# A change to a kernel

A Trainium2 kernel in raw Bass. Each change is traced through the code before it is run; then its result is given, and at the end why.

## The inputs

From the reference program:

~~~python
kernel_name = 'mk_adaln_attn_ffn_d1_seqx_r8_e28fe4'
~~~

The reference program's inputs, by name, type and shape:

~~~text
x: float32 [8, 128, 512]
itok_B_3_7: int32 [8]
itok_B_0_23: int32 [8]
L0_cond_weight: float32 [8, 512, 512]
L0_attn_wq: float32 [512, 512]
L0_attn_wk: float32 [128, 512]
L0_attn_wv: float32 [128, 512]
L0_attn_wo: float32 [512, 512]
L0_cond2_W: float32 [512, 512]
L0_cond2_b: float32 [512]
L0_cond2_lora_As: float32 [32, 512, 16]
L0_cond2_lora_Bs: float32 [32, 16, 512]
L0_ffn_gate_q: int32 [1376, 512]
L0_ffn_gate_scale: float32 [1376]
L0_ffn_gate_A: float32 [512, 32]
L0_ffn_gate_B: float32 [32, 1376]
L0_ffn_up_q: int32 [1376, 512]
L0_ffn_up_scale: float32 [1376]
L0_ffn_up_A: float32 [512, 32]
L0_ffn_up_B: float32 [32, 1376]
L0_ffn_down_q: int32 [512, 1376]
L0_ffn_down_scale: float32 [512]
L0_ffn_down_A: float32 [1376, 32]
L0_ffn_down_B: float32 [32, 512]
~~~

## The kernel

This version passes the check below. Parts that the changes do not touch are left out, as marked.

~~~python
from contextlib import ExitStack
import concourse.bass as bass
from concourse import mybir
ALU = mybir.AluOpType
ACT = mybir.ActivationFunctionType
AX_X = mybir.AxisListType.X
F32 = mybir.dt.float32
F32R = mybir.dt.float32r
BF16 = mybir.dt.bfloat16
I32 = mybir.dt.int32
P = 128
H = 512
KB = H // P
B, S = 8, 128
HALVES = 2
NB = B // HALVES
T = NB * S
NH, NKV, HD = 32, 8, 16
GROUPS = NH // NKV
PAIRS = NKV // 2
QK_SCALE = HD ** -0.5
ADAPTERS, SLOTS, R2 = 8, 32, 16
R = 32
I_TILES = 11
IP = I_TILES * P
PROJ = 6
Q_ZERO, Q_STEP, LR_SCALE, LORA_SCALE = 7.5, 0.005, 0.02, 2.0
D_CHUNKS = (I_TILES + 1) // 2
W_CHUNKS = I_TILES + D_CHUNKS
U_CHUNKS = W_CHUNKS - I_TILES % 2
PROJ_BANK = (4, 5, 6, 7, 0, 2)
ROT = 1 + GROUPS
S_BANK = (4, 5, 3)
ST_BANK = (6, 7)
LATE = D_CHUNKS - 3
ORDER = [x for s in range(8 * NB) for x in [("scores", s)] + ([("max", s // 8 - 1)] if s > 8 and s % 8 == 1 else [])]
ORDER.append(("max", NB - 1))
LEAD = 14
ON = NB - 1 + GROUPS
ST_ORDER = [0, 2, 4, 6, 1, 3, 5, 7]
MASKED = -1e30
REC = 0
KSEL_AT = (2, 4)
EVACUATE_AT = 3
NORMALISE_AT = 1
SPLIT_AT = 2
SHIFT_AT = 6
RECIPROCALS_AT = (28, 29, 30, 31)
VALUES_AT = (0, 2)
WARM = (8, 12, 12, 3, 2, 10)
def adaln_attn_ffn(nc, xT, ids, cond_w, proj_w, wo_w, c2_w, c2_b, c2_A, c2_B, gu_q, dn_q, scales,
                   gA, uA, gB, uB, dA, dB, rope_tab, causal, eye, key_rows, head_cols, out):
    with ExitStack() as ctx:
        def sb(name, shape, dt):
            return ctx.enter_context(nc.sbuf_tensor(name, shape, dt))
        def sem(name):
            return ctx.enter_context(nc.semaphore(name))
        bank = [ctx.enter_context(nc.psum_tensor(f"bank{k}", [P, T], F32)) for k in range(8)]
        projw = sb("projw", [P, 2, KB, PROJ * P], F32R)
        wow = sb("wow", [P, 2, KB, H], F32R)
        guA = sb("guA", [P, 2, KB, 4, R], F32R)
        guB = sb("guB", [P, 2, IP], F32R)
        dnA = sb("dnA", [P, I_TILES, 4, R], F32R)
        dnB = sb("dnB", [P, H], F32R)
        headsel = sb("headsel", [NH, NKV, P], F32R)
        rope = sb("rope", [P, 2, S], F32)
        maskq = sb("maskq", [P, NB * S], BF16)
        eyef = sb("eyef", [P, P], F32)
        eyeb = sb("eyeb", [P, P], BF16)
        keyrow = sb("keyrow", [P, 4], F32)
        headcol = sb("headcol", [NH, GROUPS], F32)
        headrow = sb("headrow", [NH, NKV], F32)
        ones2 = sb("ones2", [P, 2, 32], F32)
        scale = sb("scale", [P, 2 * I_TILES + KB], F32)
        bias2 = sb("bias2", [P, KB], F32)
        ids_sb = sb("ids_sb", [1, 2 * B], I32)
        xres = sb("xres", [P, KB, T], F32)
        with nc.sbuf_tensor("qlm0", [P, GROUPS, T], F32R) as qlm0:
            pass
        stage = sb("stage", [P, 4, 1024], F32)
        wf = sb("wf", [P, 2, 1024], F32R)
        vpad = sb("vpad", [P, NB, NKV, 32], F32)
        slots = sb("slots", [P, 8, T], F32)
        nrm = sb("nrm", [P, 2, T], F32)
        pv = sb("pv", [P, T], F32)
        khi = sb("khi", [P, 2, T], F32R)
        mx = sb("mx", [P, 2, NKV, GROUPS], F32)
        loraA = sb("loraA", [P, NB, KB, R2], F32)
        loraB = sb("loraB", [P, H], F32)
        lorah = sb("lorah", [P, T], F32)
        xc = sb("xc", [P, 2, KB, T], F32R)
        with nc.sbuf_tensor("rawp", [P, KB, PROJ * P], F32) as raw_proj:
            pass
        arena = sb("arena", [P, 3 * 4096], F32R)
        att = xc
        qhh = arena[:, 0:4096].rearrange("p (t j n) -> p t j n", t=2, j=GROUPS)
        x1 = arena[:, 0:4096].rearrange("p (a k n) -> p a k n", a=2, k=KB)
        khl = arena[:, 4096:8192].rearrange("p (g n) -> p g n", g=NKV)
        ksel = arena[:, 8192:12288].rearrange("p (g n) -> p g n", g=NKV)
        xb = arena[:, 4096:8192].rearrange("p (a k n) -> p a k n", a=2, k=KB)
        w2 = arena[:, 8192:12288].rearrange("p (a k n) -> p a k n", a=2, k=KB)
        z = arena[:, 11264:12288].rearrange("p (w n) -> p w n", w=2)
        xcf = xc[:, :, :, :].rearrange("p a k n -> p (a k n)")
        stage_flat = stage[:, :, :].rearrange("p a n -> p (a n)")
        slots_flat = slots[:, :, :].rearrange("p a n -> p (a n)")
        adapter = [stage_flat[:, 0:2048], stage_flat[:, 2048:4096], slots_flat[:, 2048:4096], slots_flat[:, 0:2048]]
        raw_w2 = stage_flat[:, 0:2048].rearrange("p (k n) -> p k n", k=KB)
        raw_wo = stage_flat[:, 2048:4096].rearrange("p (k n) -> p k n", k=KB)
        raw_B = stage_flat[:, 2048:2048 + IP]
        raw_dB = stage_flat[:, 2048 + IP:2048 + IP + H]
        raw_dA = stage_flat[:, 2048 + IP:2048 + IP + I_TILES * R].rearrange("p (n r) -> p n r", r=R)
        raw_guA = stage_flat[:, 2048:3072].rearrange("p (w k c r) -> p w k c r", w=2, k=KB, c=4)
        U_SLOT = (2, 3, 6, 7)
        R_SLOT = (2, 4, 5, 6, 7)
        kdup = (slots[:, 3, :], nrm[:, 1, :])
        qlm = (qlm0[:, :, :], wf[:, :, :].rearrange("p a n -> p (a n)").rearrange("p (j n) -> p j n", j=GROUPS))
        def hid(n, part):
            if n < 4:
                return xcf[:, 1024 * n + 512 * part:1024 * n + 512 * part + 512]
            at = (1024 * (n - 4) if n < 8 else 8192 + 1024 * (n - 8)) + 512 * part
            return arena[:, at:at + 512]
        def f(ap):
            return ap.bitcast(F32)
        def wi(m):
            return (m + 2) % 4
        wi_uses = [len([m for m in range(W_CHUNKS) if wi(m) == s]) for s in range(4)]
        def wait_convert(eng, i, m):
            s = wi(m)
            eng.wait_ge(s_wi[s], 16 * (i * wi_uses[s] + m // 4 + 1))
            if 2 <= m < I_TILES + 2:
                eng.wait_ge(s_gu, i * I_TILES + m - 1)
            elif m >= I_TILES + 2:
                eng.wait_ge(s_dn, i * D_CHUNKS + m - I_TILES - 1)
        s_wi = [sem(f"s_wi{n}") for n in range(4)]
        s_gu = sem("s_gu")
        s_dn = sem("s_dn")
        s_wc = [sem(f"s_wc{n}") for n in range(NB)]
        s_x = [sem(f"s_xin{n}") for n in range(NB)]
        s_ids = sem("s_ids")
        s_rawp = [sem(f"s_rawp{n}") for n in range(KB)]
        s_condb = sem("s_condb")
        s_w2raw = sem("s_w2raw")
        s_raw = [sem(f"s_raw{n}") for n in range(4)]
        s_c2 = sem("s_c2")
        s_zeros = sem("s_zeros")
        s_la = sem("s_la")
        s_lb = sem("s_lb")
        s_reshi = sem("s_reshi")
        s_reslo = sem("s_reslo")
        s_wolo = sem("s_wolo")
        s_w2lo = sem("s_w2lo")
        s_w2hi = sem("s_w2hi")
        s_wf = sem("s_wf")
        s_wfu = sem("s_wfu")
        s_hlo = sem("s_hlo")
        s_t = sem("s_t")
        s_y = sem("s_y")
        s_out = [sem(f"s_out{n}") for n in range(HALVES)]
        s_const = sem("s_const")
        s_projhi = sem("s_projhi")
        s_cond = sem("s_cond")
        s_xchi = sem("s_xchi")
        s_rope = sem("s_rope")
        s_kdup = [sem(f"s_kdup{n}") for n in range(2)]
        s_km = sem("s_km")
        s_sel = sem("s_sel")
        s_ksel = [sem(f"s_ksel{n}") for n in range(2)]
        s_ksin = sem("s_ksin")
        s_krope = sem("s_krope")
        s_projlo = sem("s_projlo")
        s_qhi = sem("s_qhi")
        s_proj = sem("s_proj")
        s_vT = sem("s_vT")
        s_on = sem("s_on")
        s_onlast = sem("s_onlast")
        s_ahi = sem("s_ahi")
        s_ST = sem("s_ST")
        s_pused = sem("s_pused")
        s_exp = sem("s_exp")
        s_x1 = sem("s_x1")
        s_x1hi = sem("s_x1hi")
        s_xbhi = sem("s_xbhi")
        s_g = sem("s_g")
        s_th = sem("s_th")
        s_h = sem("s_h")
        s_hhi = sem("s_hhi")
        s_h1 = sem("s_h1")
        s_tgu = sem("s_tgu")
        s_sw = sem("s_sw")
        s_sin = sem("s_sin")
        s_cos = sem("s_cos")
        s_alo = sem("s_alo")
        s_p = sem("s_p")
        s_x1lo = sem("s_x1lo")
        s_init = sem("s_init")
        s_headrow = sem("s_headrow")
        s_xclo = sem("s_xclo")
        s_khi = sem("s_khi")
        s_klo = sem("s_klo")
        s_qlo = sem("s_qlo")
        s_S = sem("s_S")
        s_max = sem("s_max")
        s_mT = sem("s_mT")
        s_shift = sem("s_shift")
        s_shift2 = sem("s_shift2")
        s_pv = sem("s_pv")
        s_rec = sem("s_rec")
        s_vtr = sem("s_vtr")
        s_v = sem("s_v")
        s_wo = sem("s_wo")
        s_lh = sem("s_lh")
        s_lhs = sem("s_lhs")
        s_xblo = sem("s_xblo")
        s_zp = sem("s_zp")
        s_zhi = sem("s_zhi")
        s_z = sem("s_z")
        s_u = sem("s_u")
        s_dl = sem("s_dl")
        s_dno = sem("s_dno")
        block = ctx.enter_context(nc.Block())
        @block.sync
        def _(sp):
            def load_adapter(i, b):
                a = sp.value_load(ids_sb[0:1, i * NB + b:i * NB + b + 1], min_val=0, max_val=ADAPTERS - 1)
                sp.dma_start(adapter[b], cond_w[bass.ds(a, 1)].rearrange("a p n -> p (a n)")).then_inc(s_wc[b], 16)
            def load_x(i):
                for b in range(NB):
                    sp.dma_start(xres[:, :, S * b:S * b + S], xT[i, :, :, S * b:S * b + S]).then_inc(s_x[b], 16)
            load_x(0)
            sp.dma_start(ids_sb[:, :], ids).then_inc(s_ids, 16)
            sp.wait_ge(s_ids, 16)
            for i in range(HALVES):
                if i == 0:
                    for b in range(NB):
                        load_adapter(0, b)
                    for k in range(KB):
                        sp.dma_start(raw_proj[:, k, :], proj_w[:, PROJ * P * k:PROJ * P * (k + 1)]).then_inc(s_rawp[k], 16)
                if i == 0:
                    sp.wait_ge(s_condb, 2)
                    sp.dma_start(stage_flat[:, 2048:4096], wo_w).then_inc(s_raw[0], 16)
                sp.wait_ge(s_krope, i + 1)
                for t in range(2):
                    for r in range(2):
                        sp.dma_start(kdup[t][64 * r:64 * r + 64, :],
                                     slots[64 * t:64 * t + 64, 2, :]).then_inc(s_kdup[t], 16)
                if i:
                    sp.wait_ge(s_c2, i * KB)
                sp.wait_ge(s_zeros, 4)
                for b in range(NB):
                    a = sp.value_load(ids_sb[0:1, B + i * NB + b:B + i * NB + b + 1], min_val=0, max_val=SLOTS - 1)
                    sp.dma_start(loraA[:, b, :, :].rearrange("p k r -> p (k r)"),
                                 c2_A[bass.ds(a, 1)].rearrange("a p n -> p (a n)")).then_inc(s_la, 16)
                    sp.dma_start(loraB[32 * b:32 * b + R2, :],
                                 c2_B[bass.ds(a, 1)].rearrange("a r n -> r (a n)")).then_inc(s_lb, 16)
                def load_w2():
                    sp.wait_ge(s_ST, (i + 1) * 8 * NB)
                    sp.dma_start(stage_flat[:, 0:2048], c2_w).then_inc(s_w2raw, 16)
                if i:
                    load_w2()
                else:
                    for r, parts in enumerate([[(0, gB), (IP, dB)], [(0, uB), (IP, dA)], [(0, gA), (512, uA)]]):
                        sp.wait_ge(s_reshi, (1, 3, 7)[r])
                        if r:
                            sp.wait_ge(s_reslo, 2 * r)
                        else:
                            sp.wait_ge(s_wolo, 1)
                        for at, src in parts:
                            sp.dma_start(stage_flat[:, 2048 + at:2048 + at + src.shape[1]],
                                         src).then_inc(s_raw[r + 1], 16)
                        if r == 0:
                            load_w2()
                    sp.wait_ge(s_reshi, 8)
                    sp.wait_ge(s_reslo, 5)
                for m in range(W_CHUNKS):
                    s = wi(m)
                    if m < 2:
                        sp.wait_ge(s_condb, i * (NB - 1) + 2)
                    elif m < 4:
                        sp.wait_ge(s_w2lo, i * KB + KB)
                        sp.wait_ge(s_w2hi, i * KB + KB)
                    else:
                        sp.wait_ge(s_wf, i * W_CHUNKS + m - 3)
                        sp.wait_ge(s_wfu, i * U_CHUNKS + m - 3)
                    n = 512 if m == W_CHUNKS - 1 and I_TILES % 2 else 1024
                    src = gu_q[m] if m < I_TILES else dn_q[m - I_TILES, :, 0:n]
                    sp.dma_start(stage[:, s, 0:n].bitcast(I32), src).then_inc(s_wi[s], 16)
                if i + 1 < HALVES:
                    sp.wait_ge(s_wf, (i + 1) * W_CHUNKS)
                    sp.wait_ge(s_wfu, (i + 1) * U_CHUNKS)
                    load_adapter(i + 1, 0)
                    load_adapter(i + 1, 1)
                    sp.wait_ge(s_hlo, (i + 1) * I_TILES)
                    sp.wait_ge(s_t, (i + 1) * KB)
                    load_x(i + 1)
                    load_adapter(i + 1, 2)
                for k in range(KB):
                    sp.wait_ge(s_y, i * KB + k + 1)
                    sp.dma_start(out[i, :, k], slots[:, k, :]).then_inc(s_out[i], 16)
                if i + 1 < HALVES:
                    sp.wait_ge(s_out[i], KB * 16)
                    load_adapter(i + 1, 3)
            for i in range(HALVES):
                sp.wait_ge(s_out[i], KB * 16)
        @block.scalar
        def _(act):
            for dst, src in ((rope[:, :, :], rope_tab), (maskq[:, :], causal), (eyef[:, :], eye),
                             (keyrow[:, :], key_rows), (headcol[:, :], head_cols), (scale[:, :], scales),
                             (bias2[:, :], c2_b)):
                act.dma_start(dst, src).then_inc(s_const, 16)
            def project_hi(k):
                act.wait_ge(s_rawp[k], 16)
                nc.scalar.activation(projw[:, 0, k, :], raw_proj[:, k, :], ACT.Copy).then_inc(s_projhi, 1)
            def resident_hi(r):
                act.wait_ge(s_raw[r], 16 if r == 0 else 32)
                if r == 0:
                    nc.scalar.activation(wow[:, 0, :, :], raw_wo, ACT.Copy).then_inc(s_reshi, 1)
                elif r == 1:
                    nc.scalar.activation(guB[:, 0, :], raw_B, ACT.Copy).then_inc(s_reshi, 1)
                    nc.scalar.activation(dnB[:, :], raw_dB, ACT.Copy).then_inc(s_reshi, 1)
                elif r == 2:
                    nc.scalar.activation(guB[:, 1, :], raw_B, ACT.Copy).then_inc(s_reshi, 1)
                    for c in (0, 1, 3):
                        nc.scalar.activation(dnA[:, :, c, :], raw_dA, ACT.Copy).then_inc(s_reshi, 1)
                else:
                    nc.scalar.activation(guA[:, :, :, :, :], raw_guA, ACT.Copy).then_inc(s_reshi, 1)
            for i in range(HALVES):
                if i == 0:
                    project_hi(0)
                for k in range(KB):
                    act.wait_ge(s_cond, i * KB + k + 1)
                    nc.scalar.activation(xc[:, 0, k, :], bank[k][:, :], ACT.Copy).then_inc(s_xchi, 1)
                if i == 0:
                    for k in range(1, KB):
                        project_hi(k)
                    resident_hi(0)
                    act.wait_ge(s_const, 16 * 7)
                def k_hi(t):
                    act.wait_ge(s_kdup[t], 32 * (i + 1))
                    nc.scalar.activation(khi[64:128, t, :], kdup[t][64:128, :], ACT.Copy).then_inc(s_khi, 1)
                def k_masked(t):
                    act.wait_ge(s_klo, i * 2 + t + 1)
                    for g in range(4):
                        nc.scalar.activation(khl[:, 4 * t + g, :], kdup[t], ACT.Copy,
                                             scale=keyrow[:, g:g + 1]).then_inc(s_km, 1)
                def q_hi(j):
                    act.wait_ge(s_rope, i * GROUPS + j + 1)
                    if i == 0 and j == 0:
                        act.wait_ge(s_projlo, KB)
                    for t in range(2):
                        for r in (t, 1 - t):
                            nc.scalar.activation(qhh[64 * r:64 * r + 64, t, j, :], slots[64 * t:64 * t + 64, 4 + j, :],
                                                 ACT.Copy).then_inc(s_qhi, 1)
                k_hi(0)
                k_hi(1)
                k_masked(0)
                q_hi(0)
                k_masked(1)
                act.wait_ge(s_proj, i * PROJ + PROJ)
                nc.scalar.activation(nrm[:, 0, :], bank[PROJ_BANK[-1]][:, :], ACT.Copy).then_inc(s_vT, 1)
                for j in range(1, GROUPS):
                    q_hi(j)
                def copy_shift(b):
                    act.wait_ge(s_shift, i * NB + b + 1)
                    nc.scalar.activation(qlm[1][64:64 + NH, :, S * b:S * b + S],
                                         f(qlm[0][64:64 + NH, :, S * b:S * b + S]), ACT.Copy).then_inc(s_shift2, 1)
                def evacuate(b):
                    act.wait_ge(s_pused, i * 8 + 2 * b + 2)
                    if b:
                        act.wait_ge(s_on, i * (NB - 1) + b)
                    nc.scalar.activation(pv[:, :], bank[0][:, :], ACT.Copy).then_inc(s_pv, 1)
                def attention_hi(b):
                    act.wait_ge(s_on, i * (NB - 1) + b + 1)
                    nc.scalar.activation(att[:, 0, :, S * b:S * b + S],
                                         nrm[:, b % 2, :].rearrange("p (j n) -> p j n", j=GROUPS),
                                         ACT.Copy).then_inc(s_ahi, 1)
# ... lines 376 to 400 left out
                for k in range(KB):
                    act.wait_ge(s_x1, i * KB + k + 1)
                    nc.scalar.activation(x1[:, 0, k, :], xres[:, k, :], ACT.Copy).then_inc(s_x1hi, 1)
                if i == 0:
                    resident_hi(2)
                    resident_hi(3)
                def convert(m):
                    if m == W_CHUNKS - 1 and I_TILES % 2:
                        return
                    wait_convert(act, i, m)
                    nc.scalar.activation(wf[:, m % 2, 512:1024], stage[:, wi(m), 512:1024].bitcast(I32), ACT.Copy,
                                         bias=-Q_ZERO).then_inc(s_wfu, 1)
# ... lines 413 to 418 left out
                def tanh(n):
                    act.wait_ge(s_g, i * I_TILES + n + 1)
                    nc.scalar.activation(slots[:, 4 + n % 2, :], slots[:, n % 2, :], ACT.Tanh,
                                         scale=0.5).then_inc(s_th, 1)
                def hidden_hi(n):
                    act.wait_ge(s_h, i * I_TILES + n + 1)
                    nc.scalar.activation(hid(n, 0), slots[:, U_SLOT[n % 4], :], ACT.Copy).then_inc(s_hhi, 1)
                for n in range(I_TILES):
                    gate, up = bank[4 * (n % 2)], bank[4 * (n % 2) + 1]
                    convert(n + 2)
                    act.wait_ge(s_gu, i * I_TILES + n + 1)
                    if n >= 2:
                        act.wait_ge(s_h1, i * I_TILES + n - 1)
                    nc.scalar.activation(slots[:, n % 2, :], gate[:, :], ACT.Copy,
                                         scale=scale[:, n:n + 1]).then_inc(s_tgu, 1)
                    if n >= 4:
                        act.wait_ge(s_hlo, i * I_TILES + n - 3)
                    nc.scalar.activation(slots[:, U_SLOT[n % 4], :], up[:, :], ACT.Copy,
                                         scale=scale[:, I_TILES + n:I_TILES + n + 1]).then_inc(s_tgu, 1)
# ... lines 438 to 447 left out
        def _(pool):
# ... lines 449 to 457 left out
            nc.gpsimd.tensor_tensor(wow[:, 1, :, :], raw_wo, f(wow[:, 0, :, :]), ALU.subtract).then_inc(s_wolo, 1)
            for i in range(HALVES):
                def rotate(t):
                    x, sw = slots[:, R_SLOT[t], :], slots[:, t % 2, :]
                    pool.wait_ge(s_sw, i * ROT + t + 1)
                    sw3 = sw.rearrange("p (b n) -> p b n", b=NB)
                    sin = rope[:, 1:2, :].broadcast_to([P, NB, S])
                    nc.gpsimd.tensor_tensor(sw3, sw3, sin, ALU.mult).then_inc(s_sin, 1)
                    pool.wait_ge(s_sin, i * GROUPS + t)
                    pool.wait_ge(s_cos, i * ROT + t + 1)
                    nc.gpsimd.tensor_tensor(x, x, sw, ALU.add).then_inc(s_rope, 1)
# ... lines 469 to 480 left out
                def normalise(b):
                    pool.wait_ge(s_pv, i * (NB - 1) + b + 1)
                    pool.wait_ge(s_rec, i * 16 + 4 * b + 4)
                    nc.gpsimd.tensor_tensor(nrm[:, b % 2, :], pv[:, :], nrm[:, b % 2, :], ALU.mult).then_inc(s_on, 1)
                def attention_lo(b):
                    pool.wait_ge(s_ahi, i * ON + b + 1)
                    nc.gpsimd.tensor_tensor(att[:, 1, :, S * b:S * b + S],
                                            nrm[:, b % 2, :].rearrange("p (j n) -> p j n", j=GROUPS),
                                            f(att[:, 0, :, S * b:S * b + S]), ALU.subtract).then_inc(s_alo, 1)
# ... lines 490 to 511 left out
                for k in range(KB):
                    pool.wait_ge(s_x1hi, i * KB + k + 1)
                    nc.gpsimd.tensor_tensor(x1[:, 1, k, :], xres[:, k, :], f(x1[:, 0, k, :]),
                                            ALU.subtract).then_inc(s_x1lo, 1)
                for n in range(I_TILES):
                    pool.wait_ge(s_hhi, i * I_TILES + n + 1)
                    nc.gpsimd.tensor_tensor(hid(n, 1), slots[:, U_SLOT[n % 4], :], f(hid(n, 0)),
                                            ALU.subtract).then_inc(s_hlo, 1)
        @block.vector
        def _(dve):
# ... lines 522 to 529 left out
            def resident_lo(r):
                sub = nc.vector.tensor_tensor
                dve.wait_ge(s_reshi, (1, 3, 7, 8)[r])
                if r == 3:
                    sub(guA[:, :, :, 2, :], raw_guA[:, :, :, 2, :], f(guA[:, :, :, 0, :]),
                        ALU.subtract).then_inc(s_reslo, 1)
                    return
                sub(guB[96:128, r - 1, :], raw_B[96:128], f(guB[96:128, r - 1, :]), ALU.subtract).then_inc(s_reslo, 1)
                if r == 1:
                    sub(dnB[96:128, :], raw_dB[96:128], f(dnB[96:128, :]), ALU.subtract).then_inc(s_reslo, 1)
                else:
                    sub(dnA[:, :, 2, :], raw_dA, f(dnA[:, :, 0, :]), ALU.subtract).then_inc(s_reslo, 1)
            def project_lo(k):
                dve.wait_ge(s_projhi, k + 1)
                nc.vector.tensor_tensor(projw[:, 1, k, :], raw_proj[:, k, :], f(projw[:, 0, k, :]),
                                        ALU.subtract).then_inc(s_projlo, 1)
            for i in range(HALVES):
                if i == 0:
                    project_lo(0)
                for k in range(KB):
                    dve.wait_ge(s_xchi, i * KB + k + 1)
                    nc.vector.tensor_tensor(xc[:, 1, k, :], bank[k][:, :], f(xc[:, 0, k, :]),
                                            ALU.subtract).then_inc(s_xclo, 1)
                if i == 0:
                    for k in range(1, KB):
                        project_lo(k)
                def rotate(t):
                    ps = bank[PROJ_BANK[t]]
                    dve.wait_ge(s_proj, i * PROJ + t + 1)
                    if t == 2:
                        dve.wait_ge(s_krope, i + 1)
                    if t >= 3:
                        dve.wait_ge(s_rope, i * GROUPS + t - 2)
                    nc.vector.stream_shuffle(slots[:, t % 2, :], ps[:, :],
                                             [16 * (p // 16) + (p + 8) % 16 for p in range(32)]).then_inc(s_sw, 1)
                    cos = rope[:, 0:1, :].broadcast_to([P, NB, S])
                    nc.vector.tensor_tensor(slots[:, R_SLOT[t], :].rearrange("p (b n) -> p b n", b=NB),
                                            ps[:, :].rearrange("p (b n) -> p b n", b=NB), cos,
                                            ALU.mult).then_inc(s_cos, 1)
                def rotate_k():
                    x, sw = slots[:, R_SLOT[0], :], slots[:, 0, :]
                    sw3 = sw.rearrange("p (b n) -> p b n", b=NB)
                    dve.wait_ge(s_sw, i * ROT + 1)
                    nc.vector.tensor_tensor(sw3, sw3, rope[:, 1:2, :].broadcast_to([P, NB, S]),
                                            ALU.mult).then_inc(s_ksin, 1)
                    dve.wait_ge(s_ksin, i + 1)
                    dve.wait_ge(s_cos, i * ROT + 1)
                    nc.vector.tensor_tensor(x, x, sw, ALU.add).then_inc(s_krope, 1)
                def k_lo(t):
                    dve.wait_ge(s_khi, i * 2 + t + 1)
                    nc.vector.tensor_tensor(kdup[t][64:128, :], kdup[t][64:128, :], f(khi[64:128, t, :]),
                                            ALU.subtract).then_inc(s_klo, 1)
                def q_lo(j):
                    dve.wait_ge(s_qhi, i * 16 + 4 * j + 3)
                    for t in range(2):
                        nc.vector.tensor_tensor(qlm[t][0:64, j, :], slots[64 * t:64 * t + 64, 4 + j, :],
                                                f(qhh[64 * t:64 * t + 64, t, j, :]), ALU.subtract).then_inc(s_qlo, 1)
                def maxima(s):
                    b, j, t = s // 8, s % 8 // 2, s % 2
                    at = S_BANK[ORDER.index(("scores", s)) % 3]
                    dve.wait_ge(s_S, i * 32 + s + 1)
                    nc.vector.tensor_reduce(mx[:, b % 2, 4 * t:4 * t + 4, j],
                                            bank[at][:, :].rearrange("p (g k) -> p g k", g=4),
                                            AX_X, ALU.max).then_inc(s_max, 1)
                def store_shift(b):
                    dve.wait_ge(s_mT, i * NB + b + 1)
                    at = S_BANK[ORDER.index(("max", b)) % 3]
                    mt = bank[at][0:NH, 0:S].rearrange("h (o q) -> h o q", o=1).broadcast_to([NH, GROUPS, S])
                    sel = headcol[:, :].rearrange("h (j o) -> h j o", o=1).broadcast_to([NH, GROUPS, S])
                    nc.vector.tensor_tensor(qlm[0][64:64 + NH, :, S * b:S * b + S], mt, sel,
                                            ALU.mult).then_inc(s_shift, 1)
                def reciprocal(b, j):
                    if j == 0:
                        dve.wait_ge(s_pused, i * 8 + 2 * b + 2)
                        if b >= 2:
                            dve.wait_ge(s_alo, i * ON + b - 1)
                    nc.vector.reciprocal(nrm[:, b % 2, S * j:S * j + S], bank[1 + b % 2][:, S * j:S * j + S]).then_inc(s_rec, 1)
                rotate(0)
                rotate_k()
                rotate(1)
                rotate(2)
                k_lo(0)
                k_lo(1)
                rotate(3)
                rotate(4)
                def read(n):
                    kind, at = ORDER[n]
                    (maxima if kind == "scores" else store_shift)(at)
                q_lo(0)
                read(0)
                read(1)
                q_lo(1)
                read(2)
                read(3)
                q_lo(2)
                for n in range(4, 8):
                    read(n)
                q_lo(3)
                for n in range(8, 11):
                    read(n)
                dve.wait_ge(s_vtr, i + 1)
                vt = bank[1][:, :].rearrange("p (b m c d) -> p b m c d", b=NB, m=PAIRS, c=2)
                vp = vpad[:, :, :, :].rearrange("p b (m c) n -> p b m c n", c=2)
                for c in range(2):
                    nc.vector.tensor_copy(vp[:, :, :, c, 16 * c:16 * c + 16], vt[:, :, :, c, :]).then_inc(s_v, 1)
                todo = [(b, j) for b in range(NB - 1) for j in range(GROUPS)]
                for n in range(11, len(ORDER)):
                    read(n)
                    if n in RECIPROCALS_AT:
                        reciprocal(*todo.pop(0))
                for b, j in todo:
                    reciprocal(b, j)
                b = NB - 1
                for j in range(GROUPS):
                    reciprocal(b, j)
                    dve.wait_ge(s_rec, i * 16 + 4 * b + j + 1)
                    nc.vector.tensor_tensor(nrm[:, b % 2, S * j:S * j + S], bank[0][:, S * j:S * j + S],
                                            nrm[:, b % 2, S * j:S * j + S], ALU.mult).then_inc(s_onlast, 1)
                if i == 0:
                    resident_lo(1)
                for k in range(KB):
                    dve.wait_ge(s_wo, i * KB + k + 1)
                    nc.vector.tensor_tensor(xres[:, k, :], bank[4 + k][:, :], xres[:, k, :],
                                            ALU.add).then_inc(s_x1, 1)
                if i == 0:
                    resident_lo(2)
                    resident_lo(3)
                for b in range(NB):
                    dve.wait_ge(s_lh, i * NB + b + 1)
                    nc.vector.tensor_scalar(lorah[32 * b:32 * b + R2, S * b:S * b + S],
                                            bank[4][32 * b:32 * b + R2, 0:S], LORA_SCALE, None,
                                            ALU.mult).then_inc(s_lhs, 1)
                for k in range(KB):
                    dve.wait_ge(s_xbhi, i * KB + k + 1)
                    nc.vector.scalar_tensor_tensor(out=xb[:, 1, k, :], in0=bank[k][:, :], scalar=bias2[:, k:k + 1],
                                                   in1=f(xb[:, 0, k, :]), op0=ALU.add,
                                                   op1=ALU.subtract).then_inc(s_xblo, 1)
                def low_rank(k, w, ps):
                    dve.wait_ge(s_zp, i * 3 + k + 1)
                    nc.vector.tensor_copy(z[:, w, :], ps[:, :]).then_inc(s_zhi, 1)
                    dve.wait_ge(s_zhi, i * 3 + k + 1)
                    nc.vector.tensor_tensor(z[R:2 * R, w, :], ps[R:2 * R, :], f(z[R:2 * R, w, :]),
                                            ALU.subtract).then_inc(s_z, 1)
                def convert(m):
                    wait_convert(dve, i, m)
                    nc.vector.tensor_scalar(wf[:, m % 2, 0:512], stage[:, wi(m), 0:512].bitcast(I32), -Q_ZERO, None,
                                            ALU.add).then_inc(s_wf, 1)
                def hidden(n):
                    g, u, th = slots[:, n % 2, :], slots[:, U_SLOT[n % 4], :], slots[:, 4 + n % 2, :]
                    dve.wait_ge(s_th, i * I_TILES + n + 1)
                    nc.vector.scalar_tensor_tensor(out=th, in0=th, scalar=1.0, in1=g, op0=ALU.add,
                                                   op1=ALU.mult).then_inc(s_h1, 1)
                    dve.wait_ge(s_h1, i * I_TILES + n + 1)
                    dve.wait_ge(s_u, i * I_TILES + n + 1)
                    nc.vector.scalar_tensor_tensor(out=u, in0=th, scalar=0.5, in1=u, op0=ALU.mult,
                                                   op1=ALU.mult).then_inc(s_h, 1)
                convert(0)
                convert(1)
                low_rank(0, 0, bank[5])
                low_rank(1, 1, bank[6])
                for n in range(I_TILES):
                    gl, ul = bank[4 * (n % 2) + 2], bank[4 * (n % 2) + 3]
                    g, u = slots[:, n % 2, :], slots[:, U_SLOT[n % 4], :]
                    convert(n + 2)
                    dve.wait_ge(s_tgu, i * 2 * I_TILES + 2 * n + 1)
                    nc.vector.scalar_tensor_tensor(out=g, in0=gl[:, :], scalar=LR_SCALE, in1=g, op0=ALU.mult,
                                                   op1=ALU.add).then_inc(s_g, 1)
                    dve.wait_ge(s_tgu, i * 2 * I_TILES + 2 * n + 2)
                    nc.vector.scalar_tensor_tensor(out=u, in0=ul[:, :], scalar=LR_SCALE, in1=u, op0=ALU.mult,
                                                   op1=ALU.add).then_inc(s_u, 1)
                    if n:
                        hidden(n - 1)
                hidden(I_TILES - 1)
                for m in range(I_TILES + 2, LATE + I_TILES + 1):
                    convert(m)
                low_rank(2, 0, bank[0])
                for m in range(LATE + I_TILES + 1, W_CHUNKS):
                    convert(m)
                for k in range(KB):
                    dve.wait_ge(s_dl, i * KB + k + 1)
                    nc.vector.scalar_tensor_tensor(out=slots[:, k, :], in0=bank[k][:, :], scalar=LR_SCALE,
                                                   in1=xres[:, k, :], op0=ALU.mult, op1=ALU.add).then_inc(s_t, 1)
                for k in range(KB):
                    dve.wait_ge(s_t, i * KB + k + 1)
                    dve.wait_ge(s_dno, i * KB + k + 1)
                    nc.vector.scalar_tensor_tensor(out=slots[:, k, :], in0=bank[4 + k][:, :],
                                                   scalar=scale[:, 2 * I_TILES + k:2 * I_TILES + k + 1],
                                                   in1=slots[:, k, :], op0=ALU.mult, op1=ALU.add).then_inc(s_y, 1)
        @block.tensor
        def _(pe):
            mm = nc.tensor.matmul
            def split3(ps, whi, wlo, xhi, xlo, start, stop):
                mm(ps, whi, xhi, start=start, stop=False)
                mm(ps, whi, xlo, start=False, stop=False)
                return mm(ps, wlo, xhi, start=False, stop=stop)
            def keep_warm(n, k):
                for _ in range(n):
                    mm(bank[k][:, :], eyeb[:, :], maskq[:, :], start=True, stop=True)
            pe.wait_ge(s_init, 3)
            keep_warm(WARM[0], 0)
            for i in range(HALVES):
                if i:
                    pe.wait_ge(s_t, i * KB)
                    keep_warm(WARM[1], 0)
                for b in range(NB):
                    pe.wait_ge(s_x[b], i * 16 + 16)
                    pe.wait_ge(s_wc[b], i * 16 + 16)
                    w = adapter[b].rearrange("p (k n) -> p k n", k=KB)
                    for o in range(KB):
                        for k in range(KB):
                            last = mm(bank[o][:, S * b:S * b + S], w[:, k, P * o:P * o + P],
                                      xres[:, k, S * b:S * b + S], start=(k == 0), stop=(k == KB - 1))
                        if b == NB - 1:
                            last.then_inc(s_cond, 1)
                    if b < NB - 1:
                        last.then_inc(s_condb, 1)
                def project(t, k):
                    last = split3(bank[PROJ_BANK[t]][:, :], projw[:, 0, k, P * t:P * t + P],
                                  projw[:, 1, k, P * t:P * t + P], xc[:, 0, k, :], xc[:, 1, k, :],
                                  k == 0, k == KB - 1)
                    if k == KB - 1:
                        last.then_inc(s_proj, 1)
                if i:
                    pe.wait_ge(s_y, i * KB)
                for k in range(KB):
                    pe.wait_ge(s_xclo, i * KB + k + 1)
                    if i == 0:
                        pe.wait_ge(s_projlo, k + 1)
                    for t in range(2):
                        project(t, k)
                def bank_read(n):
                    if n >= 3:
                        kind, at = ORDER[n - 3]
                        if kind == "scores":
                            pe.wait_ge(s_max, i * 32 + at + 1)
                        else:
                            pe.wait_ge(s_shift, i * NB + at + 1)
                    elif n == 0:
                        pe.wait_ge(s_cos, i * ROT + 2)
                def scores(s):
                    b, j, t = s // 8, s % 8 // 2, s % 2
                    n = ORDER.index(("scores", s))
                    ps = bank[S_BANK[n % 3]]
                    if b == 0:
                        pe.wait_ge(s_km, i * 8 + 4 * t + 4)
                        pe.wait_ge(s_qhi, i * 16 + 4 * j + 2 * t + 2)
                    bank_read(n)
                    mm(ps[:, :], eyeb[:, :], maskq[:, :], start=True, stop=False)
                    mm(ps[:, :], qhh[:, t, j, S * b:S * b + S], khl[:, 4 * t:4 * t + 4, S * b:S * b + S],
                       start=False, stop=True).then_inc(s_S, 1)
                def turn_max(b):
                    n = ORDER.index(("max", b))
                    bank_read(n)
                    pe.wait_ge(s_max, i * 32 + 8 * b + 8)
                    nc.tensor.transpose(bank[S_BANK[n % 3]][0:NH, 0:S],
                                        mx[:, b % 2, :, :].rearrange("p g j -> p (g j)"),
                                        eyef[:, :]).then_inc(s_mT, 1)
                def scores_turned(s):
                    b, g = s // 8, ST_ORDER[s % 8]
                    ps = bank[ST_BANK[s % 2]]
                    if b == 0:
                        pe.wait_ge(s_ksel[g // 4], i * 16 + 16)
                        pe.wait_ge(s_sel, (i + 1) * 16 * NB)
                        pe.wait_ge(s_qlo, i * 8 + 8)
                    if s % 8 == 0:
                        pe.wait_ge(s_shift, i * NB + b + 1)
                    if g // 4 and ST_ORDER.index(4) == s % 8:
                        pe.wait_ge(s_shift2, i * NB + b + 1)
# ... lines 798 to 803 left out
                def values(b, c):
# ... lines 805 to 817 left out
                    last.then_inc(s_pused, 1)
                for t in range(2, PROJ):
                    for k in range(KB):
                        project(t, k)
# ... lines 822 to 834 left out
                def issue(n):
                    kind, at = ORDER[n]
                    (scores if kind == "scores" else turn_max)(at)
# ... lines 838 to 861 left out
                for k in range(KB):
                    pe.wait_ge(s_w2lo, i * KB + k + 1)
                    pe.wait_ge(s_x1lo, i * KB + k + 1)
                    if k == KB - 1:
                        pe.wait_ge(s_la, (i + 1) * 16 * NB)
                        for b in range(NB):
                            for kk in range(KB):
                                last = mm(bank[4][32 * b:32 * b + R2, 0:S], loraA[:, b, kk, :],
                                          xres[:, kk, S * b:S * b + S], start=(kk == 0), stop=(kk == KB - 1),
                                          tile_position=(0, 32 * b))
                            last.then_inc(s_lh, 1)
# ... lines 873 to 890 left out
                for n in range(I_TILES):
# ... lines 892 to 903 left out
                    for w in range(2):
                        last = mm(ps[2 + w][:, :], guB[:, w, P * n:P * n + P], z[:, w, :], start=True, stop=True)
                    last.then_inc(s_gu, 1)
                pe.wait_ge(s_u, i * I_TILES + I_TILES - 1)
                for c in range(D_CHUNKS):
                    m = I_TILES + c
                    if c == LATE:
                        pe.wait_ge(s_hlo, (i + 1) * I_TILES)
                        for n in range(I_TILES):
                            wt = dnA[:, n, :, :].rearrange("p c r -> p (c r)")
# ... lines 914 to 923 left out
                    for n in range(2 * c, min(2 * c + 2, I_TILES)):
                        pe.wait_ge(s_hlo, i * I_TILES + n + 1)
                        for o in range(KB):
                            wt = wf[:, m % 2, 512 * (n % 2) + P * o:512 * (n % 2) + P * o + P]
# ... lines 928 to 933 left out
def kernel(**inputs):
    import numpy as np
    import ml_dtypes
    import concourse.bacc as bacc
    from concourse.bass_utils import run_bass_kernel_spmd
    a = {k: np.asarray(v) for k, v in inputs.items()}
    def blocks(w):
        return w.reshape(-1, P, w.shape[1]).transpose(1, 0, 2).reshape(P, -1)
    def pad(w, axis):
        n = IP - w.shape[axis]
        return np.pad(w, [(0, n if d == axis else 0) for d in range(w.ndim)])
    arrays = {}
    arrays["xT"] = a["x"].reshape(HALVES, T, KB, P).transpose(0, 3, 2, 1)
    arrays["ids"] = np.concatenate([a["itok_B_3_7"], a["itok_B_0_23"]]).reshape(1, 2 * B)
    arrays["cond_w"] = a["L0_cond_weight"].transpose(0, 2, 1).reshape(ADAPTERS, KB, P, H).transpose(
        0, 2, 1, 3).reshape(ADAPTERS, P, KB * H)
    wq = a["L0_attn_wq"].reshape(NKV, GROUPS, HD, H)
# ... lines 951 to 967 left out
    arrays["gA"] = blocks(np.tile(a["L0_ffn_gate_A"], (1, 4)))
    arrays["uA"] = blocks(np.tile(a["L0_ffn_up_A"], (1, 4)))
    arrays["gB"] = np.tile(pad(a["L0_ffn_gate_B"], 1), (4, 1))
    arrays["uB"] = np.tile(pad(a["L0_ffn_up_B"], 1), (4, 1))
    arrays["dA"] = blocks(pad(a["L0_ffn_down_A"], 0))
    arrays["dB"] = np.tile(a["L0_ffn_down_B"], (4, 1))
# ... lines 974 to 976 left out
    arrays["rope_tab"] = np.tile(np.stack([np.cos(angle), np.sin(angle) * sign], 1), (P // HD, 1, 1)).astype(np.float32)
    q, k = np.arange(S)[:, None], np.arange(S)[None, :]
    arrays["causal"] = np.tile(np.where(k <= q, 0.0, MASKED), (1, NB)).astype(ml_dtypes.bfloat16)
# ... lines 980 to 984 left out
    for name, v in arrays.items():
        v = np.ascontiguousarray(v)
        ins[f"in_{name}_dram"] = v
        aps[name] = nc.dram_tensor(f"in_{name}_dram", v.shape, mybir.dt.from_np(v.dtype), kind="ExternalInput").ap()
    out = nc.dram_tensor("out_0_dram", (HALVES, P, KB, T), F32, kind="ExternalOutput").ap()
# ... lines 990 to 994 left out
~~~

## The check

Each version is built for the chip and then run in the instruction-level simulator with its race detector on. The run must end, and the outputs must be finite and agree with the reference within bounds. A version can fail by a data race, a semaphore race, a deadlock, NaN or inf, wrong values, a read of memory that it has not written, or a refusal by the build. The simulator fills memory that was never written with NaN and refuses most reads of bytes that still belong to an earlier tile.

## Change 1, to the kernel above

~~~diff
--- before.py
+++ after.py
@@ -89,8 +89,9 @@
         loraB = sb("loraB", [P, H], F32)
         lorah = sb("lorah", [P, T], F32)
         xc = sb("xc", [P, 2, KB, T], F32R)
-        with nc.sbuf_tensor("rawp", [P, KB, PROJ * P], F32) as raw_proj:
+        with nc.sbuf_tensor("raw", [P, 8192], F32) as raw:
             pass
+        raw_proj = raw[:, 0:KB * PROJ * P].rearrange("p (k n) -> p k n", k=KB)
         arena = sb("arena", [P, 3 * 4096], F32R)
         att = xc
         qhh = arena[:, 0:4096].rearrange("p (t j n) -> p t j n", t=2, j=GROUPS)
@@ -103,7 +104,8 @@
         xcf = xc[:, :, :, :].rearrange("p a k n -> p (a k n)")
         stage_flat = stage[:, :, :].rearrange("p a n -> p (a n)")
         slots_flat = slots[:, :, :].rearrange("p a n -> p (a n)")
-        adapter = [stage_flat[:, 0:2048], stage_flat[:, 2048:4096], slots_flat[:, 2048:4096], slots_flat[:, 0:2048]]
+        places = [stage_flat[:, 0:2048], stage_flat[:, 2048:4096], raw[:, 4096:6144], raw[:, 6144:8192]]
+        adapter = [places, places[2:] + places[:2]]
         raw_w2 = stage_flat[:, 0:2048].rearrange("p (k n) -> p k n", k=KB)
         raw_wo = stage_flat[:, 2048:4096].rearrange("p (k n) -> p k n", k=KB)
         raw_B = stage_flat[:, 2048:2048 + IP]
@@ -222,17 +224,18 @@
         def _(sp):
             def load_adapter(i, b):
                 a = sp.value_load(ids_sb[0:1, i * NB + b:i * NB + b + 1], min_val=0, max_val=ADAPTERS - 1)
-                sp.dma_start(adapter[b], cond_w[bass.ds(a, 1)].rearrange("a p n -> p (a n)")).then_inc(s_wc[b], 16)
-            def load_x(i):
-                for b in range(NB):
-                    sp.dma_start(xres[:, :, S * b:S * b + S], xT[i, :, :, S * b:S * b + S]).then_inc(s_x[b], 16)
-            load_x(0)
+                sp.dma_start(adapter[i][b], cond_w[bass.ds(a, 1)].rearrange("a p n -> p (a n)")).then_inc(s_wc[b], 16)
+            def load_x(i, b):
+                sp.dma_start(xres[:, :, S * b:S * b + S], xT[i, :, :, S * b:S * b + S]).then_inc(s_x[b], 16)
             sp.dma_start(ids_sb[:, :], ids).then_inc(s_ids, 16)
+            load_x(0, 0)
             sp.wait_ge(s_ids, 16)
             for i in range(HALVES):
                 if i == 0:
                     for b in range(NB):
                         load_adapter(0, b)
+                        if b + 1 < NB:
+                            load_x(0, b + 1)
                     for k in range(KB):
                         sp.dma_start(raw_proj[:, k, :], proj_w[:, PROJ * P * k:PROJ * P * (k + 1)]).then_inc(s_rawp[k], 16)
                 if i == 0:
@@ -285,20 +288,19 @@
                     src = gu_q[m] if m < I_TILES else dn_q[m - I_TILES, :, 0:n]
                     sp.dma_start(stage[:, s, 0:n].bitcast(I32), src).then_inc(s_wi[s], 16)
                 if i + 1 < HALVES:
+                    sp.wait_ge(s_gu, (i + 1) * I_TILES)
+                    load_adapter(i + 1, 0)
+                    load_adapter(i + 1, 1)
+                    sp.wait_ge(s_t, (i + 1) * KB)
+                    for b in range(NB):
+                        load_x(i + 1, b)
                     sp.wait_ge(s_wf, (i + 1) * W_CHUNKS)
                     sp.wait_ge(s_wfu, (i + 1) * U_CHUNKS)
-                    load_adapter(i + 1, 0)
-                    load_adapter(i + 1, 1)
-                    sp.wait_ge(s_hlo, (i + 1) * I_TILES)
-                    sp.wait_ge(s_t, (i + 1) * KB)
-                    load_x(i + 1)
                     load_adapter(i + 1, 2)
+                    load_adapter(i + 1, 3)
                 for k in range(KB):
                     sp.wait_ge(s_y, i * KB + k + 1)
                     sp.dma_start(out[i, :, k], slots[:, k, :]).then_inc(s_out[i], 16)
-                if i + 1 < HALVES:
-                    sp.wait_ge(s_out[i], KB * 16)
-                    load_adapter(i + 1, 3)
             for i in range(HALVES):
                 sp.wait_ge(s_out[i], KB * 16)
         @block.scalar
@@ -604,6 +606,8 @@
                         if b >= 2:
                             dve.wait_ge(s_alo, i * ON + b - 1)
                     nc.vector.reciprocal(nrm[:, b % 2, S * j:S * j + S], bank[1 + b % 2][:, S * j:S * j + S]).then_inc(s_rec, 1)
+                if i:
+                    dve.wait_ge(s_out[i - 1], KB * 16)
                 rotate(0)
                 rotate_k()
                 rotate(1)
@@ -734,7 +738,7 @@
                 for b in range(NB):
                     pe.wait_ge(s_x[b], i * 16 + 16)
                     pe.wait_ge(s_wc[b], i * 16 + 16)
-                    w = adapter[b].rearrange("p (k n) -> p k n", k=KB)
+                    w = adapter[i][b].rearrange("p (k n) -> p k n", k=KB)
                     for o in range(KB):
                         for k in range(KB):
                             last = mm(bank[o][:, S * b:S * b + S], w[:, k, P * o:P * o + P],
~~~

### Trace

**Step 1. The hunks in order.**
- Allocation: `raw_proj` (3072 fp32 columns) becomes a view of a new scoped tensor `raw` of 8192 columns, freed before `arena`.
- `adapter` becomes `[places, places[2:] + places[:2]]`, indexed `[i][b]`. The places are two halves of `stage`, plus `raw[:, 4096:6144]` and `raw[:, 6144:8192]`. The `slots` places go away.
- sp prologue: `load_x(i, b)` is now per batch, and the ids load comes first. It touches `s_x[b]` and `s_wc[b]`.
- sp tail of half 0: adapters 0 and 1 load after `s_gu`, x after `s_t`, adapters 2 and 3 after `s_wf`/`s_wfu`. Waits on `s_hlo` and on `s_out[i]` before adapter 3 are gone.
- vector: a wait on `s_out[i - 1]` is placed before `rotate(0)` when `i` is nonzero.
- tensor: the weight view uses `adapter[i][b]`.

**Step 2. Where do the bytes lie, and do they fit?** `raw` is opened after `xc` and closed before `arena`, so both start at the same offset. `raw` takes 32768 bytes per partition, `arena` 12288*4 = 49152. The peak is therefore still set by `arena`. Columns 0:3072 are `raw_proj`, 4096:6144 and 6144:8192 are adapters, and these do not meet. In arena terms the adapter places are `khl`, and later `xb[:, 0]` and `xb[:, 1]`. `qlm0` (8192 bytes) is opened and closed just before `stage`, so it lies on `stage_flat[:, 0:2048]`, place 0.

**Step 3. Operand legality.** `raw` is F32, as `slots` was. The matmul reads `w[:, k, P*o:P*o+P]` as F32 against F32 `xres`. Each place is 2048 = 4*512 columns, matching `(k n)` with k=4, and the DMA source row has KB*H = 2048. Nothing changes in kind.

**Step 4. Half 0, first trips.** sp issues ids, x0, waits `s_ids` 16, then a0, x1, a1, x2, a2, x3, a3, then four `raw_proj` pieces. PE for b waits `s_x[b]` 16 and `s_wc[b]` 16, one DMA per semaphore, so each full 16 means that piece has landed. The value load still follows `s_ids`. `places[2]` and `places[3]` are read by PE for b=2,3.

Who overwrites them next? `k_masked` writes `khl` after `s_klo`, which follows `s_khi`, `s_kdup`, `s_krope`, and finally `s_proj`, which PE raises after the cond matmuls in program order. Matmuls complete in that order by the Trainium skill's TensorE page. Place 1 is overwritten by `wo_w` after `s_condb` 2, which means b=0 and b=1 are done. Place 0 is overwritten by `q_lo`, again behind `s_proj`.

The pool initialisation lines are left out; `khl` is written whole by `k_masked`, all 8 groups on 128 partitions, so no printed line calls for a memset of it.

**Step 5. Can adapters 0 and 1 of half 1 land on live `xb`?** They go to arena 4096:8192 after `s_gu` >= 11. `last.then_inc(s_gu, 1)` sits on the final matmul of each gate/up tile, so 11 means all eleven tiles have completed, earlier low-rank matmuls with them. Other users of that range late in half 0: `hid(4..7)` is 0:4096, `hid(8..10)` is 8192:11264, `z` is 11264:12288. None overlaps.

DVE's read of `xb[:, 0]` precedes `convert(0)`; sp had waited `s_wf` >= 13 for m=16, so that read is behind it. ACT's write of `xb[:, 0]` precedes through `s_xbhi`. The final sums read `xres` and banks, not `xb`. The left-out lines 914 to 923 lie in the down-projection, whose printed operands are `dnA` and `wf`; they are not guessed at.

**Step 6. `xres` reload.** The wait is `s_t` >= 4, raised only by the first final loop, four per half. Those are DVE's last reads of `xres`; the second loop reads banks 4..7, `scale` and `slots`. PE's LoRA reads precede `s_gu`. Pool's `x1lo` reads precede too, since PE waits `s_x1lo`. ACT's `x1hi` reads are covered by the same chain. The dropped `s_hlo` protected slots 6 and 7, which nothing loads into now.

**Step 7. Adapters 2 and 3 of half 1.** They go to `stage` 0:2048 and 2048:4096, after `s_wf` >= 17 and `s_wfu` >= 16. W_CHUNKS is 11+6 = 17, U_CHUNKS 16, so every conversion has read `stage`. Next overwriters in half 1: chunks m=0,1 use slots 2 and 3, that is place 1, now holding b=3. Their wait is `s_condb` >= 3+2 = 5, which covers only b=0 and b=1. Is b=3 still being read?

sp passed `sp.wait_ge(s_krope, i + 1)` = 2 earlier in the same half; DVE raises that after `s_proj` 7, and PE issues project after all cond matmuls. So the old wait is too weak alone, yet the queue is already past b=3. `load_w2` to place 0 waits `s_ST` 64, later still. `q_lo` and `store_shift` into `qlm0` also follow projection, hence b=2.

**Step 8. Output reads against new writes of `slots`.** Out DMAs read slots 0..3. The old chain went `s_out` -> adapter 3 -> PE -> everything. With it gone, which half-1 instruction writes `slots` first? DVE's `stream_shuffle` in `rotate(0)`, right after the added `dve.wait_ge(s_out[i - 1], KB * 16)`: 64, from four DMAs of 16. Pool's `rotate` waits `s_sw`, so it inherits this. `kdup` DMAs wait `s_krope`. ACT's printed writes of `slots` are in the FFN. DVE's preceding `xclo` ops write only `xc`.

**Step 9. What may start earlier now?** PE's b=3 cond and ACT's `xchi` can overlap DVE's `s_y` loop. PE begins after `s_t` 4, so banks 0..3 are free; DVE reads banks 4..7. ACT reads banks 0..3 only. ACT overwrites `xc`, which holds `hid(0..3)`; PE's down matmuls finished in order, and pool's reads are behind `s_hlo` 11, which PE waited. Projection to banks 4 and 5 is held by `pe.wait_ge(s_y, i * KB)`.

**Step 10. Deadlock and counts.** sp in half 0 waits `s_gu` 11, `s_t` 4, `s_wf` 17, `s_wfu` 16 with all 17 chunks already issued; each producer finishes without anything sp issues later. Then `s_y` 1..4 and the output DMAs. DVE raises `s_y` before waiting `s_out[0]`, so no cycle arises. `s_wc[b]` and `s_x[b]` start their second 16 only after PE has consumed the first, because `s_gu` and `s_t` are later than cond of half 0. `s_out[0]` has no other incrementer.

**Step 11. Weighing.** No fault was found. The riskiest new access is the b=3 adapter in `stage` 2048:4096 under a too-small `s_condb` wait, closed by `sp.wait_ge(s_krope, i + 1)`. Next is the load onto `xb`, closed by `sp.wait_ge(s_gu, (i + 1) * I_TILES)`. The forecast is that the version passes, with the left-out pool and tensor lines as the remaining doubt.

Verdict before the run: it passes the check (chance of passing: 90 in 100).

### Result

The version passed the check.

## Why change 1 passed

A near version failed with a data race:

~~~text
RaceCondition: Single-core race (core 0)
WRITE(slots) without proper synchronization with prior op READ(slots) that updates s_out0 to 16, but this WRITE only waited on s_out0 >= 0. The prior op is SDMA packets on HWDGE queue of SP (qSPDynamicHW) engines 0,1,2,3,4,5,6,7,8,9,10,11,12,13,14,15 (#58 on engine 0).
Prior Instruction I-316 :  SP DMACopy wait:S[s_y]>=1 out=[dt.float32@out_0_dram_set:[[2048, 128], [1, 512]]] in=[dt.float32@slots_set:[[4096, 128], [1, 512]]] queue=qSPDynamicHW mode=Copy oob_is_err=True cce_op=AluOpType.bypass single_packet=False ant_dge_precooked=True  update:S[s_out0]+=16
[cut]
~~~

From that version to this one:

~~~diff
--- before.py
+++ after.py
@@ -607,4 +607,6 @@
                             dve.wait_ge(s_alo, i * ON + b - 1)
                     nc.vector.reciprocal(nrm[:, b % 2, S * j:S * j + S], bank[1 + b % 2][:, S * j:S * j + S]).then_inc(s_rec, 1)
+                if i:
+                    dve.wait_ge(s_out[i - 1], KB * 16)
                 rotate(0)
                 rotate_k()
~~~

In the kernel before this change, `adapter[3]` was `slots_flat[:, 0:2048]`. sp therefore ran `sp.wait_ge(s_out[i], KB * 16)` before `load_adapter(i + 1, 3)`, and PE needed that load (`s_wc[3]`) before it finished the conditioning. Every half-1 write of slots 0..3, the part that the half-0 output DMAs read, thus came after those reads (`load_adapter(i + 1, 2)` wrote slots 4..7 earlier, which they do not read). The change moves the adapters out of `slots` and drops that wait. Up to the first half-1 projections PE then waits only on `s_t`, `s_x`, `s_wc`, `s_y` and `s_xclo`, and none of these waits for an output DMA to complete. `s_y` shows that DVE has written the sums, not that a DMA has read them.

The rule comes from the Trainium skill: DMA data is settled only by the full completion count. Four DMAs of 16 make 64, which is what `dve.wait_ge(s_out[i - 1], KB * 16)` asks for. It stands before `rotate(0)`, whose `stream_shuffle` into `slots[:, 0, :]` is the first half-1 write there. Pool's `rotate` inherits it through `s_sw`, and the `kdup` reads and `s_rope` writes follow.

The near version lacks only those two lines. Its message names I-316, the output DMA that waits `s_y` >= 1 and reads `slots`, so k = 0 of half 0, against a write that "only waited on s_out0 >= 0". The writing instruction is cut off; likely it is that `stream_shuffle`.

On a chip. No chip run of this version is shown, and a pass in the simulator leaves that open.

The trace in hindsight. The forecast was right. Step 8 decided it: it saw the old `s_out` chain vanish, found the first half-1 writer and the added wait of 64. Step 11 ranks b=3 in `stage` as riskiest, yet the near version broke on the Step 8 access; the Step 7 hazard really is closed by `s_krope` >= 2. Steps 4, 5 and 8 lean partly on left-out pool, ACT and tensor lines; the pass settles those doubts for the simulator only.

To carry over. When a buffer is moved and the DMA wait that guarded its old place is removed, list everything else that wait ordered through the load, and check that the first new writer of the old bytes still waits for the full count of the DMAs reading them.
